# A change to a kernel

A Trainium2 kernel in raw Bass. Each change is traced through the code before it is run; then its result is given, and at the end why.

## The inputs

From the reference program:

~~~python
kernel_name = 'mk_decoder_preln_d1_seqx_r8_14fb7f'
~~~

The reference program's inputs, by name, type and shape:

~~~text
x: float32 [8, 128, 256]
ctx_2048: float32 [8, 128, 256]
mask_Bx1x2048_fk1: float32 [8, 1, 256]
L0_attn_w_qkv: float32 [768, 256]
L0_attn_w_out: float32 [256, 256]
L0_attn_w_c1: float32 [64, 256]
L0_attn_w_c2: float32 [1, 64]
L0_xattn_Wq: float32 [128, 128]
L0_xattn_bq: float32 [128]
L0_xattn_Wk: float32 [128, 128]
L0_xattn_bk: float32 [128]
L0_xattn_Wv: float32 [128, 128]
L0_xattn_bv: float32 [128]
L0_ffn_expert_bias: float32 [8]
L0_ffn_gate_w: float32 [8, 256]
L0_ffn_w1: float32 [8, 128, 256]
L0_ffn_w2: float32 [8, 256, 128]
L0_ffn_w3: float32 [8, 128, 256]
L0_ffn_sw1: float32 [128, 256]
L0_ffn_sw2: float32 [256, 128]
L0_ffn_sw3: float32 [128, 256]
~~~

## The kernel

This version passes the check below. Parts that the changes do not touch are left out, as marked.

~~~python
from contextlib import ExitStack
import concourse.bass as bass
from concourse import mybir
import numpy as np
F32 = mybir.dt.float32
BF16 = mybir.dt.bfloat16
ALU = mybir.AluOpType
ACT = mybir.ActivationFunctionType
AX = mybir.AxisListType
P = 128
B, D = 8, 256
PAIRS = B // 2
H = 16
HD1, HD2 = D // H, P // H
E = 8
# ... lines 16 to 26 left out
HALF, U = P // 2, H // 2
# ... lines 28 to 31 left out
UP0, UP1, MISC, DOWN = 4, 5, 6, 7
PV, SEL = UP0, UP1
KEY_BANK, VALUE_BANK = 2, 3
BOTH, FIRST, SECOND = slice(0, 2), slice(0, 1), slice(1, 2)
TURN0, TURN1 = PAIRS - 1, PAIRS
def columns(batches):
    return slice(P * batches.start, P * batches.stop)
class Banks:
    def __init__(self, turn, up, logits, gates, down):
# ... lines 41 to 47 stand in the diff
        return Banks(MISC, (MISC, SEL), MISC, DOWN, DOWN)
    return Banks(UP0, (UP0, UP1), UP0, DOWN, DOWN)
PAIR_BANKS = (0, 2, MISC)
SELF_BANKS = (DOWN, MISC)
# ... lines 52 to 58 stand in the diff
def wait(engine, sem, count):
    if count > 0:
        engine.wait_ge(sem, count)
def out_bank(j):
    return MISC if j else 1
def query_bank(c):
    return MISC if c else KEY_BANK
def place_bank(i, a):
    return (0, 2)[a] if i == PAIRS - 1 else SEL
# ... lines 68 to 82 left out
def decoder(nc, x, ctx_in, mask, wqkv, wout, wq, wk, wv, bq, bk, bv, ebias, gate, w13, w2,
            cos, sin, keep_qk, keep_kq, ident, lower, out):
    with ExitStack() as stack:
# ... lines 86 to 89 left out
        ps = stack.enter_context(nc.psum_tensor("ps", [P, 8, 512], F32))
# ... lines 91 to 102 left out
        id_f = sb("id_f", [P, P])
# ... lines 104 to 136 left out
        stack2 = [[sb(f"stack2_{p}{n}", [P, U, 2, D], BF16) for n in "qk"] for p in range(2)]
# ... lines 138 to 155 left out
        gates = sb("gates", [P, 2, E])
        gT = sb("gT", [E, D])
        g_bc = sb("g_bc", [P, E, D])
# ... lines 159 to 245 left out
        exp2 = sem("exp2")
# ... lines 247 to 249 left out
        x2_chain = sem("x2_chain")
# ... lines 251 to 258 left out
        gates_ready = sem("gates_ready")
        g_ps = sem("g_ps")
        gT_sb = sem("gT_sb")
        spread_ps = sem("spread_ps")
        spread_sb = sem("spread_sb")
# ... lines 264 to 266 left out
        u_ready = sem("u_ready")
# ... lines 268 to 274 left out
        def x2_read(turn):
            return 3 * turn + 2
# ... lines 277 to 285 left out
        def _(sp):
# ... lines 287 to 290 left out
            def load_masks(i):
                sp.dma_start(m_bc[:, i % 3], mask[2 * i:2 * i + 2].rearrange("a o t -> o a t").broadcast_to([P, 2, D])
# ... lines 293 to 314 left out
            def cross_mask_rows(i):
                for n in range(2):
                    for s in range(2):
                        rows = d_mrow[n, i, s].rearrange("j d a t -> (j d) (a t)").rearrange("r (o n) -> r o n", o=1)
                        sp.dma_start(stack2[i % 2][n][MASK_SLOTS[s]::STEP2].rearrange("r u a t -> r u (a t)"),
                                     rows.broadcast_to([2 * HD2, U, 2 * D])).then_inc(mask2_ld[i % 2], 16)
            def cross_max(i, a):
                sp.wait_ge(mT2_sb, 2 * i + a + 1)
                for half in range(2):
                    first = HALF * half + MAX_ROW2
                    sp.dma_start(stack2[i % 2][0][first:first + 2 * STEP2 + 1:STEP2, :, a, :],
                                 mT2[HALF * half:HALF * half + 3 * U, a, :]).then_inc(mrow2_ld[a], 16)
# ... lines 327 to 332 left out
            def gates_store(turn, batches=BOTH):
                cols = columns(batches)
                sp.wait_ge(gT_sb, turn + 1)
                sp.dma_start(d_gates[:, cols], gT[:, cols]).then_inc(g_st, 16)
            def gates_load(turn, batches=BOTH):
                cols = columns(batches)
                sp.wait_ge(g_st, 16 * (turn + 1))
                for q in range(E // 2):
                    rows = d_gates[2 * q:2 * q + 2, cols].rearrange("(o e) t -> o e t", o=1)
                    sp.dma_start(g_bc[:, 2 * q:2 * q + 2, cols],
                                 rows.broadcast_to([P, 2, cols.stop - cols.start])).then_inc(g_ld[q], 16)
# ... lines 344 to 351 left out
            def body(i, has_experts, has_self, has_next):
# ... lines 353 to 355 left out
                if has_experts:
                    gates_store(f)
                if has_next:
                    self_part(s, 1)
                if has_experts:
                    gates_load(f)
                if has_next:
                    self_part(s, 2)
                cross_max(i, 0)
# ... lines 365 to 382 left out
                cross_max(i, 1)
# ... lines 384 to 386 left out
            sp.dma_start(id_f[:], ident).then_inc(ld_ident, 16)
# ... lines 388 to 416 left out
            for i in range(1, PAIRS - 2):
                body(i, True, True, True)
            body(PAIRS - 2, True, True, False)
            cross_max(PAIRS - 1, 0)
            gates_store(PAIRS - 2)
# ... lines 422 to 429 stand in the diff
        @block.tensor
        def _(pe):
            def self_turn(j):
                pe.wait_ge(xn1_ready, j + 1)
                wait(pe, rope_read, 2 * min(j, 2))
                wait(pe, o2_sb, 2 * (j - 2))
                for k in range(KT):
                    for a in range(2):
                        mm = pe.transpose(ps[:, UP0, D * k + P * a:D * k + P * (a + 1)],
                                          xn1[:, a, P * k:P * (k + 1)], id_f[:])
                mm.then_inc(xT1_ps, 1)
            def self_project(j, n):
# ... lines 442 to 444 left out
                elif n == 1:
                    pe.wait_ge(v1_ready, j + 1)
                elif j == 1:
                    pe.wait_ge(rope_read, 1)
                elif j == 2:
                    pe.wait_ge(attn_ready, 1)
                else:
                    pe.wait_ge(x2_chain, x2_read(2 * (j - 3) + 1))
# ... lines 453 to 467 left out
            def self_max_scores(j, c):
# ... lines 469 to 473 left out
                elif c == 1:
                    if j == 0:
                        pe.wait_ge(v1_ready, 1)
                    elif j == 1:
# ... lines 478 to 497 left out
            def self_exp_scores(j, c, banks):
# ... lines 499 to 502 left out
                elif c >= len(banks):
# ... lines 504 to 513 left out
            def self_values(j, c):
# ... lines 515 to 520 left out
                for n in range(4):
                    mm = pe.matmul(ps[32 * n:32 * n + 32, DOWN, P * g:P * (g + 1)], v1[:, j % 2, a, 4 * g + n, :],
                                   prob1[:, c % 2, P * n:P * (n + 1)], start=True, stop=True)
                mm.then_inc(values1, 1)
            def self_place(j, a):
# ... lines 526 to 528 left out
                elif j == 0:
                    pe.wait_ge(rope_read, 3)
                elif j + 1 < PAIRS:
                    pe.wait_ge(rope_read, 2 * j + 3)
                else:
                    pe.wait_ge(x2_chain, x2_read(2 * (j - 2) + 1))
                for q in range(2):
                    for parity in range(2):
                        mm = pe.matmul(ps[HALF * parity:HALF * (parity + 1), (SEL, MISC)[a], D * q:D * (q + 1)],
# ... lines 538 to 566 left out
            def cross_max_scores(i, a, u, pair):
# ... lines 568 to 583 left out
                if i == PAIRS - 1:
                    if a == 0 and u == 0:
                        pe.wait_ge(mT2_sb, 2 * i)
                    elif a == 0 and u > 5:
                        pe.wait_ge(exp2, 16 * i + u - 7)
                    else:
                        pe.wait_ge(max2_done, 16 * i + U * a + u)
                elif a == 0 and u < 2:
                    wait(pe, exp2, 16 * i - 1 + u if i else 0)
                elif a == 0 or u < 5:
                    pe.wait_ge(max2_done, 16 * i + U * a + u - 1 + (a and u == 4))
                if a == 1 and u > 4 and i < PAIRS - 1:
                    pe.wait_ge(exp2, 16 * i + u - 4)
# ... lines 597 to 603 left out
            def cross_turn_max(i, a):
                pe.wait_ge(mparts2_ready, 2 * i + a + 1)
                mT = ps[:, turn_bank(i, a), :].bitcast(BF16)
                for t in range(2):
                    mm = pe.transpose(mT[:, P * t:P * (t + 1)], mparts2[:, a, t], id_b[:])
                mm.then_inc(mT2_ps, 1)
            def cross_exp_scores(i, a, u, pair):
                p = i % 2
                if u == 0:
                    pe.wait_ge(mrow2_ld[a], 32 * (i + 1))
                if i == PAIRS - 1:
                    if a == 0 and u == 0:
                        pe.wait_ge(mT2_sb, 2 * i + 1)
                    elif a == 0:
# ... lines 618 to 628 stand in the diff
                    pe.wait_ge(max2_done, 16 * i + 11)
                elif u < 5 and u != 1:
                    pe.wait_ge(max2_done, 16 * i + (13, 14, 16)[u - 2])
                elif u > 4:
                    pe.wait_ge(exp2, 16 * i + u - 1)
                for t in range(2):
                    for half in range(2):
                        rows = slice(HALF * half, HALF * (half + 1))
                        mm = pe.matmul(ps[:, PAIR_BANKS[pair] + half, D * t:D * (t + 1)],
                                       stack2[p][1][rows, u, a, P * t:P * (t + 1)],
                                       stack2[p][0][rows, u, a, :], start=True, stop=True)
                mm.then_inc(scores_b2, 1)
            def cross_values(i, a, g, t):
                if t == 0:
                    pe.wait_ge(exp2, 16 * i + U * a + 2 * g + 2)
                    if g == 0:
                        pe.wait_ge(v2_ready, i + 1)
                        if a == 1:
                            pe.wait_ge(o2_sb, 2 * i + 1)
                        elif i == 0:
                            pe.wait_ge(rope_read, 6)
                        elif i < PAIRS - 1:
                            pe.wait_ge(u_ready, 9 * i)
                        else:
                            pe.wait_ge(o2_sb, 2 * i)
                windows = v2[:, 2 * a + t].rearrange("p h c -> p (h c)")
                for n in range(4):
                    h = 4 * g + n
                    first = 32 * h - HD2 * (g % 2)
                    mm = pe.matmul(ps[32 * n:32 * n + 32, PV, D * (g // 2):D * (g // 2 + 1)],
                                   windows[:, first:first + 32], prob[:, h % 8, D * t:D * (t + 1)],
                                   start=(g % 2 == 0 and t == 0), stop=(g % 2 == 1 and t == 1), skip_group_check=True)
                if t == 1:
                    mm.then_inc(values2, 1)
            def cross_place(i, a):
                pe.wait_ge(o2_sb, 2 * i + a + 1)
                if a == 1 and i < PAIRS - 1:
                    pe.wait_ge(x2_chain, x2_read(2 * i))
                elif a == 1:
                    pe.wait_ge(exp2, 16 * PAIRS)
                elif i == PAIRS - 1:
                    pe.wait_ge(exp2, 16 * i + U)
                elif i == 0:
                    pe.wait_ge(attn_ready, 3)
                else:
                    pe.wait_ge(u_ready, 9 * i)
                for q in range(2):
                    for g in range(2):
                        mm = pe.matmul(ps[HALF * g:HALF * (g + 1), place_bank(i, a), D * q:D * (q + 1)],
                                       own2[:, q], o2[:, g, :], start=True, stop=True)
                mm.then_inc(placed2, 1)
            def experts_turn(i, batches=BOTH):
                bank, rows = banks_of(i, batches), range(batches.start, batches.stop)
                if batches == BOTH:
                    if i + 3 < PAIRS:
                        pe.wait_ge(rope_read, 2 * (i + 4))
                    elif i + 2 < PAIRS:
# ... lines 686 to 688 left out
                elif batches == FIRST:
                    pe.wait_ge(exp2, 16 * (PAIRS - 1) + U)
                else:
                    pe.wait_ge(exp2, 16 * PAIRS)
                pe.wait_ge(xn3_ready, i + 1)
                for k in range(KT):
                    for a in rows:
                        mm = pe.transpose(ps[:, bank.turn, D * k + P * a:D * k + P * (a + 1)],
                                          xn3[:, a, P * k:P * (k + 1)], id_f[:])
                mm.then_inc(xT3_ps, 1)
            def experts_score(i, batches=BOTH):
# ... lines 700 to 708 left out
            def expert_up(i, n, batches=BOTH):
                e, u, cols = ORDER[n], 9 * i + n, columns(batches)
                if n > 1:
                    pe.wait_ge(u_ready, u - 1)
                if u == 0:
                    pe.wait_ge(ld_experts, 16 * 6)
                if n == 0:
                    pe.wait_ge(ez_ready, i + 1)
                    wait(pe, u_ready, 9 * i)
                if n == 1 and batches == BOTH:
                    if i + 2 < PAIRS:
# ... lines 720 to 727 stand in the diff
                    for k in range(KT):
                        mm = pe.matmul(ps[:, banks_of(i, batches).up[n % 2], D * w + cols.start:D * w + cols.stop],
                                       w13_sb[:, e, k, w, :], xn3T[:, k, cols], start=(k == 0), stop=(k == KT - 1))
                mm.then_inc(up, 1)
            def experts_gates(i, batches=BOTH):
                pe.wait_ge(gates_ready, i + 1)
# ... lines 734 to 753 stand in the diff
                    mm = pe.matmul(ps[:, banks_of(i, batches).down, D * a:D * (a + 1)], hT[:, n % 2, P * a:P * (a + 1)],
                                   w2_sb[:, e, :], start=(n == 0 and a == batches.start), stop=(n == E),
                                   skip_group_check=True)
                mm.then_inc(down, 1)
            def body(i, has_experts, has_self, has_next):
                j, s, f = i + 1, i + 2, i - 1
                order = LEAD if i else LATE
                for step in range(9):
                    if step == 0:
                        for u in order[0]:
                            cross_max_scores(i, 0, u, u % 2)
# ... lines 765 to 768 left out
                    if has_experts and step == 0:
                        cross_place(f, 1)
                    if has_self and step > 0:
                        self_values(j, step - 1)
                    if step > 0:
                        for u in order[step]:
                            cross_max_scores(i, 0, u, u % 2)
# ... lines 776 to 789 left out
                if has_experts:
                    expert_up(f, 0)
                    experts_gates(f)
                    expert_up(f, 1)
                for k in range(E + 2):
                    if has_experts and k + 2 <= E:
                        expert_up(f, k + 2)
                    if k == 0:
                        cross_turn_max(i, 0)
# ... lines 799 to 805 left out
                    if 3 < k < 8:
                        cross_max_scores(i, 1, k - 4, k % 2)
                    if has_experts and k > 0:
                        expert_down(f, k - 1)
                for n, (kind, u, pair) in enumerate(JOBS):
                    if (kind, u) == ("exp", 1):
# ... lines 812 to 815 left out
                    if kind == "exp":
                        cross_exp_scores(i, 0, u, pair)
                        if u >= 2:
                            cross_values(i, 0, (u - 2) // 2, u % 2)
                    else:
                        cross_max_scores(i, 1, u, pair)
                    if (kind, u) == ("exp", 5):
                        cross_turn_max(i, 1)
                for t in range(2):
                    cross_values(i, 0, 3, t)
                for u in range(U + 2):
                    if u < U:
                        cross_exp_scores(i, 1, u, u % 2)
                    if has_next and u < 8:
                        self_max_scores(s, u)
                    if u >= 2:
                        cross_values(i, 1, (u - 2) // 2, u % 2)
                    if u == 2:
                        cross_place(i, 0)
                    if has_self and not has_next:
                        for n in EARLY[u]:
                            cross_max_scores(j, 0, n, 2)
# ... lines 838 to 875 left out
            cross_place(last - 1, 1)
            cross_max_scores(last, 0, 6, 0)
            cross_max_scores(last, 0, 7, 1)
            experts_turn(last - 1)
            experts_score(last - 1)
            cross_turn_max(last, 0)
            cross_max_scores(last, 1, 0, 1)
            expert_up(last - 1, 0)
            experts_gates(last - 1)
            expert_up(last - 1, 1)
# ... lines 886 to 917 stand in the diff
                if k == 0:
                    cross_place(last, 1)
                if k > 0:
                    expert_down(TURN0, k - 1, FIRST)
                if k == 4:
                    experts_turn(TURN1, SECOND)
                if k == 5:
                    experts_score(TURN1, SECOND)
# ... lines 926 to 932 stand in the diff
                if k > 0:
                    expert_down(TURN1, k - 1, SECOND)
        @block.scalar
        def _(act):
            def self_tokens(j):
                act.wait_ge(xT1_ps, j + 1)
                wait(act, up, 9 * (j - 3))
                act.copy(xn1T[:].rearrange("p k s -> p (k s)"), ps[:, UP0, :]).then_inc(xT1_sb, 1)
            def self_values_copy(j):
# ... lines 942 to 945 left out
                act.copy(v1[:, j % 2, :, :, 0:HD1], ps[:, UP0 if j else MISC, :].rearrange("p (a h d) -> p a h d", a=2, h=H)
                         ).then_inc(v1_ready, 1)
            def self_high(j):
                act.wait_ge(rope_done, 2 * j + 2)
                wait(act, stack1_ld, N_STACK1 * j)
                act.copy(parts1[:, 0], qk1[:]).then_inc(high1, 1)
            def self_mid(j):
                act.wait_ge(rest1_ready, j + 1)
                act.copy(parts1[:, 1], qk1[:]).then_inc(mid1, 1)
            def self_turn_max(j):
                act.wait_ge(mT1_ps, j + 1)
                act.copy(mT1[:], ps[0:3 * H, MISC, :].bitcast(BF16)[:, 0:D]).then_inc(mT1_sb, 1)
# ... lines 958 to 962 left out
            def self_out(j, a):
                act.wait_ge(values1, 8 * j + 4 * a + 4)
                wait(act, placed1, 2 * (j - 1) + a + 1)
                act.copy(o1[:, :, P * a:P * (a + 1)], ps[:, DOWN, :].rearrange("p (g s) -> p g s", g=4)
                         ).then_inc(o1_sb, 1)
            def turn_max(i, a):
                act.wait_ge(mT2_ps, 2 * i + a + 1)
                wait(act, mrow2_ld[a], 32 * i)
                act.copy(mT2[:, a, :], ps[:, turn_bank(i, a), :].bitcast(BF16)[:, 0:D]).then_inc(mT2_sb, 1)
            def exponential(i, a, u, pair):
                n = U * a + u
                act.wait_ge(scores_b2, 16 * i + n + 1)
                if n % 2 == 0:
                    wait(act, values2, 8 * i + n // 2 - 1)
                bank = PAIR_BANKS[pair]
                act.activation(prob[:, 2 * (u % 4):2 * (u % 4) + 2, :], ps[:, bank:bank + 2, :], ACT.Exp).then_inc(exp2, 1)
            def cross_out(i, a):
                act.wait_ge(values2, 8 * i + 4 * a + 4)
                wait(act, placed2, 2 * i + a)
                act.copy(o2[:].rearrange("p g s -> p (g s)"), ps[:, PV, :]).then_inc(o2_sb, 1)
            def cross_high(c, n):
# ... lines 984 to 988 left out
                act.copy(parts2[:, 0], qk2[:]).then_inc(high2[n], 1)
            def cross_mid(c, n):
                act.wait_ge(rest2_ready[n], c + 1)
                act.copy(parts2[:, 1], qk2[:]).then_inc(mid2[n], 1)
            def experts_tokens(i, batches=BOTH):
                cols = columns(batches)
                act.wait_ge(xT3_ps, i + 1)
                act.copy(xn3T[:, :, cols],
                         ps[:, banks_of(i, batches).turn, :].rearrange("p (k s) -> p k s", k=KT)[:, :, cols]
                         ).then_inc(xT3_sb, 1)
            def experts_logits(i, batches=BOTH):
                act.wait_ge(logits, i + 1)
                act.activation(ez[:, batches, :].rearrange("p a e -> p (a e)"),
                               ps[:, banks_of(i, batches).logits, E * batches.start:E * batches.stop], ACT.Exp, scale=-1.0
                               ).then_inc(ez_ready, 1)
            def tanh_up(i, n, batches=BOTH):
                cols = columns(batches)
# ... lines 1006 to 1011 stand in the diff
                act.copy(gT[:, cols], ps[0:E, banks_of(i, batches).gates, D + cols.start:D + cols.stop]).then_inc(gT_sb, 1)
            def body(i, has_experts, has_self, has_next):
                j, s, f = i + 1, i + 2, i - 1
                if has_experts:
                    cross_out(f, 1)
# ... lines 1017 to 1025 left out
                if has_experts:
                    experts_tokens(f)
# ... lines 1028 to 1031 left out
                if has_experts:
                    experts_logits(f)
                if has_next:
                    self_mid(s)
                if has_experts:
                    experts_gates(f)
                for k in range(E + 1):
                    if has_experts:
                        tanh_up(f, k)
                    if k == 0:
                        turn_max(i, 0)
# ... lines 1043 to 1050 left out
                for kind, u, pair in JOBS:
                    if kind == "exp":
                        exponential(i, 0, u, pair)
                    if (kind, u) == ("exp", 5):
                        turn_max(i, 1)
                cross_out(i, 0)
                for u in range(U):
                    exponential(i, 1, u, u % 2)
# ... lines 1059 to 1072 left out
            act.dma_start(bv_sb[:], bv.broadcast_to([P, P])).then_inc(ld_cross, 16)
# ... lines 1074 to 1076 left out
            act.dma_start(ebias_sb[:], ebias.broadcast_to([P, E])).then_inc(ld_gate, 16)
            act.dma_start(gate_sb[:], gate.rearrange("(k p) n -> p k n", p=P)).then_inc(ld_gate, 16)
            act.dma_start(lower_sb[:].rearrange("p e f -> p (e f)"), lower.broadcast_to([P, E * E])).then_inc(ld_gate, 16)
# ... lines 1080 to 1097 left out
            body(PAIRS - 2, True, True, False)
            last = PAIRS - 1
            cross_out(last - 1, 1)
            experts_tokens(last - 1)
            experts_logits(last - 1)
            turn_max(last, 0)
# ... lines 1104 to 1121 stand in the diff
                    cross_out(last, 1)
# ... lines 1123 to 1132 stand in the diff
        def _(pool):
            nc.gpsimd.memset(minus_half[:], -0.5).then_inc(small_fills, 1)
            def inverse_deviation(which, turn):
                pool.wait_ge(var_ready[which], turn + 1)
                nc.gpsimd.tensor_tensor(rstd[:], var_eps[:], minus_half[:], ALU.pow).then_inc(rstd_ready[which], 1)
            def self_sine(j):
                for n in range(2):
                    pool.wait_ge(rope_read, 2 * j + n + 1)
                    part = swapped[:, n, :].rearrange("p (g s) -> p g s", g=4)
                    nc.gpsimd.tensor_tensor(part, part, sin_sb[:].rearrange("p (o s) -> p o s", o=1)
                                            .broadcast_to([P, 4, P]), ALU.mult).then_inc(sin_done, 1)
            def cross_mask_values(c):
                pool.wait_ge(v2t_ready, c + 1)
                wait(pool, values2, 8 * c)
                for n in range(4):
                    keep = m_col[:, c % 3, n // 2, n % 2:n % 2 + 1].rearrange("p (o u) -> p o u", o=1)
                    ins = nc.gpsimd.tensor_tensor(v2[:, n, :, 0:HD2], v2t[:, n, :].rearrange("p (h d) -> p h d", h=H),
                                                  keep.broadcast_to([P, H, HD2]), ALU.mult)
# ... lines 1151 to 1156 left out
            def expert_product(i, n, batches=BOTH):
                u, cols = 9 * i + n, columns(batches)
                pool.wait_ge(u_ready, u + 1)
# ... lines 1160 to 1218 left out
            nc.gpsimd.tensor_copy(own1[:].rearrange("p q (n d) -> p q n d", n=4),
                                  id_f[:].rearrange("p (n q d) -> p q n d", n=4, q=2)).then_inc(owns, 1)
            for q in range(2):
                nc.gpsimd.tensor_copy(own2[:, q].rearrange("p (j n d) -> p j n d", j=2, n=4),
                                      id_f[:].rearrange("p (n q j d) -> p q j n d", n=4, q=2, j=2)[:, q]).then_inc(owns, 1)
# ... lines 1224 to 1236 left out
            inverse_deviation(0, 2)
            body(0, False, True, True)
            for i in range(1, PAIRS - 2):
                body(i, True, True, True)
            body(PAIRS - 2, True, True, False)
            cross_mask_values(PAIRS - 1)
# ... lines 1243 to 1249 stand in the diff
                if n == 3:
                    inverse_deviation(2, TURN1)
            for n in range(E + 1):
                expert_product(TURN1, n, SECOND)
        @block.vector
        def _(dve):
            v = nc.vector
            ln = [Chain(dve, s, 2) for s in (ln1_chain, ln2_chain, ln3_chain)]
            def layer_norm(which, turn, src, xn, ready, batches=BOTH):
# ... lines 1259 to 1275 left out
            def mask_rows():
# ... lines 1277 to 1295 left out
                for c in range(3):
                    src = mrow_q[:, c:c + 1, :]
                    ins = v.tensor_copy(mrow_k[:, 3 + 3 * c:6 + 3 * c, :], src.broadcast_to([B, 3, D]))
# ... lines 1299 to 1315 left out
            def self_rope(j, n):
                dve.wait_ge(proj1, 2 * j + n + 1)
                v.tensor_tensor(qk1[:, n, :].rearrange("p (g s) -> p g s", g=4),
                                ps[:, (UP1, UP0)[n], :].rearrange("p (g s) -> p g s", g=4),
                                cos_sb[:].rearrange("p (o s) -> p o s", o=1).broadcast_to([P, 4, P]), ALU.mult)
                v.stream_shuffle(swapped[:, n, :], ps[:, (UP1, UP0)[n], :], [lane ^ U for lane in range(32)]
# ... lines 1322 to 1337 left out
            def self_normalise(j, a):
                cols = slice(P * a, P * (a + 1))
                own = ps[:, (SEL, MISC)[a], :].rearrange("p (q c s) -> p q c s", q=2, c=KT)
# ... lines 1341 to 1350 left out
            x2c = Chain(dve, x2_chain, 3)
# ... lines 1352 to 1372 left out
            def cross_value_bias(c):
                dve.wait_ge(v2_proj, c + 1)
                wait(dve, v2_ready, c)
                v.tensor_tensor(v2t[:], ps[:, VALUE_BANK, :].rearrange("p (n c) -> p n c", n=4),
                                bv_sb[:].rearrange("p (o c) -> p o c", o=1).broadcast_to([P, 4, P]), ALU.add
                                ).then_inc(v2t_ready, 1)
            def cross_max(i, a, u, pair):
                bank = PAIR_BANKS[pair]
                dve.wait_ge(scores_a2, 16 * i + U * a + u + 1)
                v.tensor_reduce(max2[:, a].rearrange("p t (j u) -> p j t u", j=2)[:, :, :, u],
                                ps[:, bank:bank + 2, :].rearrange("p j (t s) -> p j t s", t=2), AX.X, ALU.max
                                ).then_inc(max2_done, 1)
            def cross_max_parts(i, a):
                dve.wait_ge(max2_done, 16 * i + U * (a + 1))
                if i == 0 and a == 0:
                    dve.wait_ge(fills2, 3)
                parts = mparts2[:, a].rearrange("p t (j r) -> p (t j) r", j=2)
                max_parts(mp2, 2 * i + a, max2[:, a].rearrange("p t (j u) -> p (t j) u", j=2),
                          mrest2[:, a].rearrange("p t (j u) -> p (t j) u", j=2),
                          [parts[:, :, U * c:U * (c + 1)] for c in range(3)], mparts2_ready)
# ... lines 1393 to 1403 left out
            def experts_norm(i, batches=BOTH):
                p = (PAIRS - 1 if batches == SECOND else i) % 3
                dve.wait_ge(x2_ready, 2 * PAIRS if batches == SECOND else 2 * i + batches.stop)
                if batches == BOTH:
                    dve.wait_ge(xT1_ps, min(i + 4, PAIRS))
                layer_norm(2, i, xr[:, p], xn3, xn3_ready, batches)
            def read_up(i, n, batches=BOTH):
                cols = columns(batches)
                dve.wait_ge(up, 9 * i + n + 1)
                wait(dve, th_ready, 9 * i + max(n - 1, 0))
                wait(dve, wu_ready, 9 * i + max(n - 1, 0))
                src = ps[:, banks_of(i, batches).up[n % 2], :].rearrange("p (w t) -> p w t", w=2)[:, :, cols]
# ... lines 1416 to 1423 stand in the diff
                    ins = v.tensor_tensor(u13[:, n % 2, :, cols], src,
                                          gate_row.broadcast_to([P, 2, cols.stop - cols.start]), ALU.mult)
                ins.then_inc(u_ready, 1)
            def hidden(i, n, batches=BOTH):
                cols = columns(batches)
# ... lines 1429 to 1433 left out
            def experts_route(i, batches=BOTH):
                b, nb = batches, batches.stop - batches.start
                dve.wait_ge(ez_ready, i + 1)
                if i == 0:
                    dve.wait_ge(ld_gate, 16 * 3)
                route.start(i)
                route.link(v.tensor_scalar(den[:, b], ez[:, b], 1.0, None, ALU.add))
                route.link(v.reciprocal(score[:, b], den[:, b]))
                route.link(v.tensor_tensor(biased[:, b], score[:, b],
                                           ebias_sb[:].rearrange("p (o e) -> p o e", o=1).broadcast_to([P, nb, E]),
                                           ALU.add))
                other = biased[:, b].rearrange("p a (o f) -> p a o f", o=1).broadcast_to([P, nb, E, E])
                own = biased[:, b].rearrange("p a (e o) -> p a e o", o=1).broadcast_to([P, nb, E, E])
                v.tensor_tensor(above[:, b], other, own, ALU.is_gt)
                route.link(v.tensor_tensor(equal[:, b], other, own, ALU.is_equal))
                route.link(v.tensor_tensor(equal[:, b], equal[:, b],
                                           lower_sb[:].rearrange("p (o e) f -> p o e f", o=1)
                                           .broadcast_to([P, nb, E, E]), ALU.mult))
                route.link(v.tensor_tensor(above[:, b], above[:, b], equal[:, b], ALU.add))
                route.link(v.tensor_reduce(rank[:, b], above[:, b], AX.X, ALU.add))
                v.scalar_tensor_tensor(gates[:, b], rank[:, b], 2.0, score[:, b], ALU.is_lt, ALU.mult
                                       ).then_inc(gates_ready, 1)
                route.end()
            def experts_finish(i, batches=BOTH):
                p = (PAIRS - 1 if batches == SECOND else i) % 3
                dve.wait_ge(down, 9 * (i + 1))
                v.scalar_tensor_tensor(xr[:, p, batches], ps[:, banks_of(i, batches).down, :]
                                       .rearrange("p (a d) -> p a d", a=2)[:, batches], 0.5,
                                       xr[:, p, batches], ALU.mult, ALU.add).then_inc(x3_ready, 1)
            def body(i, has_experts, has_self, has_next):
# ... lines 1464 to 1467 left out
                for u in range(2):
                    cross_max(i, 0, u, u % 2)
                if has_experts:
                    cross_out(f, 1)
                    experts_norm(f)
                for u in range(2, 6):
                    cross_max(i, 0, u, u % 2)
# ... lines 1475 to 1481 left out
                cross_max(i, 0, 6, 0)
                if has_experts:
                    experts_route(f)
                cross_max(i, 0, 7, 1)
                cross_max_parts(i, 0)
                if has_experts:
                    read_up(f, 0)
                if has_self:
                    self_normalise(j, 1)
                for k in range(E + 1):
                    if has_experts and k < E:
                        read_up(f, k + 1)
# ... lines 1494 to 1504 left out
                    if 3 < k < 8:
                        cross_max(i, 1, k - 4, k % 2)
                if has_experts:
                    experts_finish(f)
                for kind, u, pair in JOBS:
                    if kind == "max":
                        cross_max(i, 1, u, pair)
                cross_max_parts(i, 1)
# ... lines 1513 to 1518 left out
                if has_self and not has_next:
                    for u in range(4):
                        cross_max(j, 0, u, 2)
                cross_out(i, 0)
                if has_self and not has_next:
                    for u in range(4, 6):
                        cross_max(j, 0, u, 2)
# ... lines 1526 to 1529 left out
            v.tensor_copy(id_b[:], id_f[:]).then_inc(consts, 1)
            v.tensor_copy(keep_sb[:], keep_f[:].rearrange("p n (o s) -> p n o s", o=1).broadcast_to([P, 2, 4, P])
# ... lines 1532 to 1565 left out
            cross_out(last - 1, 1)
            experts_norm(last - 1)
            for u in (6, 7):
                cross_max(last, 0, u, u - 6)
            cross_max_parts(last, 0)
            experts_route(last - 1)
# ... lines 1572 to 1588 stand in the diff
                for k in range(E + 1):
                    if k < E:
                        read_up(turn, k + 1, batches)
                    hidden(turn, k, batches)
                    if k == 0 and batches == FIRST:
                        cross_out(PAIRS - 1, 1)
                    if k == 2 and batches == FIRST:
                        experts_norm(TURN1, SECOND)
                    if k == 7 and batches == FIRST:
                        experts_route(TURN1, SECOND)
                experts_finish(turn, batches)
def _tables():
# ... lines 1601 to 1603 left out
    cos = np.repeat(np.tile(np.cos(angle), (2, 1)), U, axis=0).astype(np.float32)
    sin = np.repeat(np.tile(np.sin(angle), (2, 1)) * sign, U, axis=0).astype(np.float32)
# ... lines 1606 to 1608 left out
    return cos, sin, keep, np.ascontiguousarray(keep.T), np.eye(P, dtype=np.float32), lower
def kernel(**inputs):
# ... lines 1611 to 1613 left out
    parity, depth, low = np.arange(2)[:, None, None], np.arange(HD1)[None, :, None], np.arange(U)[None, None, :]
# ... lines 1615 to 1617 left out
    half, pair = np.arange(2)[:, None, None], np.arange(U)[None, None, :]
# ... lines 1619 to 1634 left out
    for name, a in arrays.items():
        a = np.ascontiguousarray(a)
        feed[f"in_{name}"] = a
        args.append(nc.dram_tensor(f"in_{name}", a.shape, mybir.dt.from_np(a.dtype), kind="ExternalInput").ap())
    args.append(nc.dram_tensor("out_0", (B, P, D), F32, kind="ExternalOutput").ap())
# ... lines 1640 to 1642 left out
~~~

## The check

Each version is built for the chip and then run in the instruction-level simulator with its race detector on. The run must end, and the outputs must be finite and agree with the reference within bounds. A version can fail by a data race, a semaphore race, a deadlock, NaN or inf, wrong values, a read of memory that it has not written, or a refusal by the build. The simulator fills memory that was never written with NaN and refuses most reads of bytes that still belong to an earlier tile.

## Change 1, to the kernel above

~~~diff
--- before.py
+++ after.py
@@ -41,7 +41,7 @@
         self.turn, self.up, self.logits, self.gates, self.down = turn, up, logits, gates, down
 def banks_of(i, batches):
     if batches == FIRST:
-        return Banks(1, (SEL, 0), 1, 1, 1)
+        return Banks(1, (0, SEL), 1, None, 1)
     if batches == SECOND:
         return Banks(3, (3, MISC), 3, None, PV)
     if i == PAIRS - 2:
@@ -52,7 +52,14 @@
 JOBS = (("exp", 0, 0), ("max", 4, 1), ("exp", 1, 2), ("max", 5, 0), ("exp", 2, 1), ("max", 6, 2), ("exp", 3, 0),
         ("max", 7, 1), ("exp", 4, 1), ("exp", 5, 0), ("exp", 6, 1), ("exp", 7, 0))
 EARLY = ((0,), (1,), (2,), (3,), (), (), (), (4,), (5,), ())
-SPREAD = (DOWN, 2)
+LAST_JOBS = ((("exp", 0), ("max", 1), ("exp", 1), ("max", 2), ("exp", 2), ("max", 3)),
+             (("values", 0), ("exp", 3), ("max", 4)),
+             (("exp", 4), ("values", 1), ("max", 5)),
+             (("exp", 5), ("max", 6)),
+             (("values", 2), ("exp", 6), ("max", 7)),
+             (("exp", 7),), (("values", 3),), (), (), ())
+SPREAD = ((SEL, 1), (DOWN, 2))
+LAST_PAIR = (1, 1, 1, 2, 1, 2, 1, 2)
 LEAD = ((0, 1), (2,), (3,), (), (4,), (5,), (6,), (), (7,))
 LATE = ((), (), (), (0, 1), (), (2, 3), (4,), (5,), (6, 7))
 ORDER = (E,) + tuple(range(E))
@@ -422,8 +429,6 @@
             gates_load(PAIRS - 2)
             cross_max(PAIRS - 1, 1)
             store(PAIRS - 2)
-            gates_store(TURN0, FIRST)
-            gates_load(TURN0, FIRST)
             store_batch(TURN0, 0)
             store_batch(TURN1, 1)
             sp.wait_ge(out_st, 16 * (PAIRS + 1))
@@ -618,11 +623,11 @@
                         pe.wait_ge(exp2, 16 * i + u)
                     elif u == 0:
                         pe.wait_ge(mT2_sb, 2 * i + 2)
-                    elif u == 1:
+                    elif u == 3:
                         pe.wait_ge(x3_ready, i)
                         pe.wait_ge(u_ready, 9 * i)
                     else:
-                        pe.wait_ge(exp2, 16 * i + U + u - 1)
+                        pe.wait_ge(exp2, 16 * i + U + u - (u > 3))
                 elif a == 1:
                     pe.wait_ge(exp2, 16 * i + U + max(u - 1, 0))
                 elif u == 0:
@@ -720,8 +725,10 @@
                         pe.wait_ge(attn_ready, 2 * (i + 2) + 1)
                     else:
                         pe.wait_ge(x2_chain, x2_read(2 * i + 1))
+                if n == 0 and batches == FIRST:
+                    pe.wait_ge(x2_chain, x2_read(2 * TURN0))
                 if n == 1 and batches == FIRST:
-                    pe.wait_ge(x2_chain, x2_read(2 * TURN0))
+                    pe.wait_ge(spread_sb, 1)
                 if n == 1 and batches == SECOND:
                     pe.wait_ge(exp2, 16 * PAIRS)
                 for w in range(2):
@@ -734,20 +741,25 @@
                 for a in range(batches.start, batches.stop):
                     mm = pe.transpose(ps[0:E, banks_of(i, batches).gates, D + P * a:D + P * (a + 1)], gates[:, a, :], id_f[:])
                 mm.then_inc(g_ps, 1)
-            def gates_spread():
-                pe.wait_ge(gates_ready, TURN1 + 1)
-                pe.wait_ge(x2_chain, x2_read(2 * TURN0 + 1))
-                pe.wait_ge(exp2, 16 * PAIRS)
+            def gates_spread(i, a):
+                pe.wait_ge(gates_ready, i + 1)
+                if a == 0:
+                    pe.wait_ge(u_ready, 9 * TURN0)
+                else:
+                    pe.wait_ge(x2_chain, x2_read(2 * TURN0 + 1))
+                    pe.wait_ge(exp2, 16 * PAIRS)
                 for e in range(E):
-                    mm = pe.matmul(ps[:, SPREAD[e // 4], P * (e % 4):P * (e % 4 + 1)],
-                                   gates[:, 1, e:e + 1].broadcast_to([P, P]), id_f[:], start=True, stop=True)
+                    mm = pe.matmul(ps[:, SPREAD[a][e // 4], P * (e % 4):P * (e % 4 + 1)],
+                                   gates[:, a, e:e + 1].broadcast_to([P, P]), id_f[:], start=True, stop=True)
                     if e % 4 == 3:
                         mm.then_inc(spread_ps, 1)
             def expert_down(i, n, batches=BOTH):
                 e = ORDER[n]
                 pe.wait_ge(h_ready, 9 * i + n + 1)
-                if n == 0 and batches != SECOND:
+                if n == 0 and batches == BOTH:
                     pe.wait_ge(gT_sb, i + 1)
+                if n == 0 and batches == FIRST:
+                    pe.wait_ge(spread_sb, 2)
                 if n == 0 and batches == SECOND:
                     pe.wait_ge(o2_sb, 2 * PAIRS)
                 for a in range(batches.start, batches.stop):
@@ -886,32 +898,34 @@
             for k in range(E + 2):
                 if k + 2 <= E:
                     expert_up(last - 1, k + 2)
-                if k < 4:
-                    for u in (2 * k, 2 * k + 1):
+                for kind, u in LAST_JOBS[k]:
+                    if kind == "exp":
                         cross_exp_scores(last, 0, u, 0)
-                if 0 < k < 5:
-                    for t in range(2):
-                        cross_values(last, 0, k - 1, t)
-                if k < 7:
-                    cross_max_scores(last, 1, k + 1, 1)
-                if k == 5:
-                    cross_place(last, 0)
+                    elif kind == "max":
+                        cross_max_scores(last, 1, u, 1)
+                    else:
+                        for t in range(2):
+                            cross_values(last, 0, u, t)
                 if k > 0:
                     expert_down(last - 1, k - 1)
+                if k == 5:
+                    cross_turn_max(last, 1)
                 if k == 7:
+                    cross_place(last, 0)
+                if k > 6:
+                    cross_exp_scores(last, 1, k - 7, LAST_PAIR[k - 7])
+            for u in range(3, U + 2):
+                if u < U:
+                    cross_exp_scores(last, 1, u, LAST_PAIR[u])
+                for n in ((0, 1) if u == 3 else (u - 2,)):
+                    cross_values(last, 1, n // 2, n % 2)
+                if u == 4:
                     experts_turn(TURN0, FIRST)
-                if k == 8:
+                if u == 6:
                     experts_score(TURN0, FIRST)
-                    cross_turn_max(last, 1)
-            for u in range(U + 2):
-                if u < U:
-                    cross_exp_scores(last, 1, u, 2 if u % 2 else 1)
-                if u >= 2:
-                    cross_values(last, 1, (u - 2) // 2, u % 2)
-                if u == 3:
-                    experts_gates(TURN0, FIRST)
-                if u > 7:
-                    expert_up(TURN0, u - 8, FIRST)
+            expert_up(TURN0, 0, FIRST)
+            gates_spread(TURN0, 0)
+            expert_up(TURN0, 1, FIRST)
             for k in range(E + 2):
                 if k + 2 <= E:
                     expert_up(TURN0, k + 2, FIRST)
@@ -926,7 +940,7 @@
             for n in range(2):
                 expert_up(TURN1, n, SECOND)
                 if n == 0:
-                    gates_spread()
+                    gates_spread(TURN1, 1)
             for k in range(E + 2):
                 if k + 2 <= E:
                     expert_up(TURN1, k + 2, SECOND)
@@ -1006,6 +1020,11 @@
                 act.wait_ge(u_ready, 9 * i + n + 1)
                 wait(act, h_ready, 9 * i + max(n - 1, 0))
                 act.activation(tanh_u[:, n % 2, cols], u13[:, n % 2, 0, cols], ACT.Tanh, scale=0.5).then_inc(th_ready, 1)
+            def spread(a):
+                for q in range(2):
+                    act.wait_ge(spread_ps, 2 * a + q + 1)
+                    act.copy(g_bc[:, 4 * q:4 * q + 4, P * a:P * (a + 1)],
+                             ps[:, SPREAD[a][q], :].rearrange("p (e s) -> p e s", e=4)).then_inc(spread_sb, 1)
             def experts_gates(i, batches=BOTH):
                 cols = columns(batches)
                 act.wait_ge(g_ps, i + 1)
@@ -1104,18 +1123,21 @@
             experts_gates(last - 1)
             for k in range(E + 1):
                 tanh_up(last - 1, k)
-                if k < 4:
-                    for u in (2 * k, 2 * k + 1):
+                for kind, u in LAST_JOBS[k]:
+                    if kind == "exp":
                         exponential(last, 0, u, 0)
-                if k == 4:
+                if k == 6:
                     cross_out(last, 0)
-            experts_tokens(TURN0, FIRST)
-            experts_logits(TURN0, FIRST)
-            turn_max(last, 1)
-            for u in range(U):
-                exponential(last, 1, u, 2 if u % 2 else 1)
-                if u == 2:
-                    experts_gates(TURN0, FIRST)
+                    turn_max(last, 1)
+                if k > 6:
+                    exponential(last, 1, k - 7, LAST_PAIR[k - 7])
+            for u in range(2, U):
+                exponential(last, 1, u, LAST_PAIR[u])
+                if u == 4:
+                    experts_tokens(TURN0, FIRST)
+                if u == 6:
+                    experts_logits(TURN0, FIRST)
+            spread(0)
             for n in range(E + 1):
                 tanh_up(TURN0, n, FIRST)
                 if n == 0:
@@ -1123,10 +1145,7 @@
                 if n == 5:
                     experts_tokens(TURN1, SECOND)
                     experts_logits(TURN1, SECOND)
-            for q in range(2):
-                act.wait_ge(spread_ps, q + 1)
-                act.copy(g_bc[:, 4 * q:4 * q + 4, P:2 * P], ps[:, SPREAD[q], :].rearrange("p (e s) -> p e s", e=4)
-                         ).then_inc(spread_sb, 1)
+            spread(1)
             for n in range(E + 1):
                 tanh_up(TURN1, n, SECOND)
         @block.gpsimd
@@ -1243,7 +1262,7 @@
             inverse_deviation(2, PAIRS - 2)
             for n in range(E + 1):
                 expert_product(PAIRS - 2, n)
-                if n == 7:
+                if n == E:
                     inverse_deviation(2, TURN0)
             for n in range(E + 1):
                 expert_product(TURN0, n, FIRST)
@@ -1416,8 +1435,8 @@
                 if ORDER[n] == E:
                     ins = v.tensor_copy(u13[:, n % 2, :, cols], src)
                 else:
-                    if batches == SECOND:
-                        dve.wait_ge(spread_sb, ORDER[n] // 4 + 1)
+                    if batches != BOTH:
+                        dve.wait_ge(spread_sb, 2 * batches.start + ORDER[n] // 4 + 1)
                     else:
                         dve.wait_ge(g_ld[ORDER[n] // 2], 16 * (i + 1))
                     gate_row = g_bc[:, ORDER[n]:ORDER[n] + 1, cols]
@@ -1572,17 +1591,18 @@
             cross_max(last, 1, 0, 1)
             read_up(last - 1, 0)
             for k in range(E + 1):
-                if k < E:
+                if 0 < k < E:
+                    read_up(last - 1, k + 1)
+                for kind, u in LAST_JOBS[k]:
+                    if kind == "max":
+                        cross_max(last, 1, u, 1)
+                if k == 0:
                     read_up(last - 1, k + 1)
                 hidden(last - 1, k)
-                if k < 7:
-                    cross_max(last, 1, k + 1, 1)
-                if k == 5:
+                if k == 4:
+                    cross_max_parts(last, 1)
+                if k == 7:
                     cross_out(last, 0)
-                if k == 6:
-                    cross_max_parts(last, 1)
-                    experts_norm(TURN0, FIRST)
-            experts_route(TURN0, FIRST)
             experts_finish(last - 1)
             for turn, batches in ((TURN0, FIRST), (TURN1, SECOND)):
                 read_up(turn, 0, batches)
~~~

### Trace

1. Hunks in order.
 - `banks_of` FIRST: up banks become `(0, SEL)`, gates become None.
 - `LAST_JOBS`, `LAST_PAIR` and a two-row `SPREAD` appear.
 - SP: `gates_store(TURN0, FIRST)` and `gates_load(TURN0, FIRST)` go.
 - PE `cross_exp_scores` for the last pair, a = 1: the bank-6/7 waits move from u = 1 to u = 3, and the `exp2` counts change.
 - PE `expert_up` FIRST: the `x2_chain` wait moves to n = 0; n = 1 waits on `spread_sb`.
 - PE `gates_spread(i, a)` is generalised; `expert_down` FIRST waits on `spread_sb` 2.
 - PE tail: the schedule is driven by `LAST_JOBS`; `experts_turn(TURN0, FIRST)` moves into the a = 1 loop; `experts_gates(TURN0, FIRST)` goes.
 - ACT: `spread(a)` is new; the tail is reordered to match.
 - Pool: `inverse_deviation(2, TURN0)` moves from n = 7 to n = E.
 - DVE `read_up`: FIRST now waits on `spread_sb`.
 - DVE tail: maxima follow `LAST_JOBS`, `cross_max_parts` moves to k = 4, `cross_out(last, 0)` to k = 7; the `experts_norm(TURN0, FIRST)` and `experts_route(TURN0, FIRST)` lines go.

2. Constants: B = 8, so PAIRS = 4, last = 3, TURN0 = 3, TURN1 = 4, E = 8, U = 8. For FIRST, u starts at 9·3 = 27.

3. The `LAST_JOBS` order, k = 0. PE issues exp 0, max 1, exp 1, max 2, exp 2, max 3. Does max 1 in pair 1 (banks 2, 3) wait for its reader? It takes `pe.wait_ge(max2_done, 16 * i + U * a + u)` = 48 + 8 + 1 = 57, so max (1, 0) has been read. exp 1 waits `exp2` 49, which ACT's `exponential(last, 0, 0, 0)` supplies at its k = 0. DVE at k = 0 takes max 1, 2, 3 and then `read_up(2, 1)`; PE had already issued `expert_up(last - 1, 1)`. No cycle here.

4. Middle trip, k = 4 to 6. PE issues max 7 at k = 4; DVE reads it at its k = 4 and then `cross_max_parts(last, 1)`, whose wait is `max2_done` 64. PE's `cross_turn_max(last, 1)` at k = 5 waits `mparts2_ready` 8, and ACT's `turn_max(last, 1)` comes at k = 6. Values 3 is at PE k = 6, before ACT's `cross_out(last, 0)`, which needs `values2` 28. These progress.

5. a = 1 pairs: `LAST_PAIR = (1, 1, 1, 2, 1, 2, 1, 2)`. u = 1 waits 48 + 8 + 1 = 57, so exp of u = 0 has left banks 2, 3. u = 2 waits 58. u = 3 goes to banks 6, 7 after `x3_ready` 3 and `u_ready` 27. u = 4 waits 59 (u = 0..2 read); u = 5 waits 60, so u = 3 has been read; u = 7 waits 62. Each reuse is behind its reader. The first use of pair 1 by u = 0 waits `mT2_sb` 8, which follows all the maxima.

6. `prob` slots: n = 12 waits `values2` 24 + 5 = 29. PE issues group 0 of a = 1 at u == 3 with t = 0 and t = 1, giving 29. It needs `exp2` 58 and `o2_sb` 7, both earlier in ACT's order. This closes.

7. The new FIRST path. After exp u = 4 and its value step, PE issues `experts_turn(TURN0, FIRST)`. The FIRST branch waits `exp2` 48 + 8 = 56, then `pe.wait_ge(xn3_ready, i + 1)` = 4. Who raises `xn3_ready` to 4? The handle is passed by `experts_norm` to `layer_norm(2, i, xr[:, p], xn3, xn3_ready, batches)`. The calls are one per turn: `experts_norm(f)` in the bodies for turns 0 and 1, `experts_norm(last - 1)` for turn 2, then formerly `experts_norm(TURN0, FIRST)` at k == 6.

8. Was that last call moved rather than dropped? The DVE hunk replaces 17 old lines with 18 new lines. The new lines are: max, `read_up`, the loop with its two `read_up` sites, `LAST_JOBS`, `hidden`, `cross_max_parts` at k == 4, `cross_out` at k == 7, `experts_finish(last - 1)`, the `for turn, batches` line and `read_up(turn, 0, batches)`. None is a norm or a route. The code just after the hunk has only `experts_norm(TURN1, SECOND)` at k == 2 and `experts_route(TURN1, SECOND)` at k == 7. Unchanged left-out lines also existed beside the removed call, where turn counts had to match, so they do not supply a second one. No other hunk adds it.

9. Values at that point: three norms have run, so `xn3_ready` is 3 if each norm adds one, as the waits `i + 1` for turns 0, 1 and 2 require. PE waits for 4. The only remaining producer is `experts_norm(TURN1, SECOND)`, on DVE at k == 2 of the FIRST turn. DVE reaches it only past `read_up(TURN0, 0, FIRST)`, which waits `up` 9·3 + 0 + 1 = 28. The 28th `up` increment is `expert_up(TURN0, 0, FIRST)`, behind `experts_turn` in PE's program order. PE waits on DVE and DVE waits on PE.

10. Does Pool or ACT break the cycle? Pool at n == E calls `inverse_deviation(2, TURN0)`, waiting `var_ready[2]` 4, which the missing norm would have raised; Pool stops too. ACT at u == 4 calls `experts_tokens(TURN0, FIRST)`, waiting `xT3_ps` 4, which PE never sends. All four are blocked. The Trainium skill's page on debugging hangs names an unsatisfiable set of semaphore waits as a cause of kernel hangs.

11. The missing route is a second break on the same path: `experts_score` would lead to `ez`, but `gates_ready` would still be 3 when `gates_spread(TURN0, 0)` waits for 4. It lies beyond the first stop.

12. Remaining places. `gates` = None would matter only for FIRST in `experts_gates`, whose two calls are removed. `SPREAD[0] = (SEL, 1)` uses banks 5 and 1; SEL is also up bank 1, and n = 1 waits `spread_sb` 1, the copy out of SEL; the down bank 1 waits `spread_sb` 2. These close and are never reached.

13. Weighing: the bank reuse before the stop is ordered by `exp2`, `max2_done`, `x3_ready` and `u_ready` in the printed lines. The lost norm stops PE on every schedule at `xn3_ready` 4 versus 3. The forecast is a hang in the last-pair tail.

Verdict before the run: it deadlocks (chance of passing: 3 in 100).

### Result

The version deadlocked.

~~~text
DeadlockException: Deadlock detected!
simulate(): machine quiescent with 43 timeline(s) still parked — deadlock:
  core 0 I-2372: parked on SemWait { wait: SyncWait { sync_type: semaphore, id: 201, ant_name: Some("xn3_ready"), wait_mode: sem_ge_imm, wait_value: Some(4), wait_reg: None }, receive_overhead_ns: 29 }
  core 0 I-3088: parked on SemWait { wait: SyncWait { sync_type: semaphore, id: 202, ant_name: Some("xT3_ps"), wait_mode: sem_ge_imm, wait_value: Some(4), wait_reg: None }, receive_overhead_ns: 8 }
~~~

## Trying a fix

Steps 7 to 9 found it: I-2372 is the tensor wait for `xn3_ready` 4 in `experts_turn(TURN0, FIRST)`, and I-3088 is the ACT wait for `xT3_ps` 4. Step 11 names the missing route. Both calls must return, the route after `experts_finish(last - 1)`, because its `ez_ready` 4 needs `x3_ready` 3.

~~~diff
--- before.py
+++ after.py
@@ -1604,5 +1604,7 @@
                 if k == 7:
                     cross_out(last, 0)
+                    experts_norm(TURN0, FIRST)
             experts_finish(last - 1)
+            experts_route(TURN0, FIRST)
             for turn, batches in ((TURN0, FIRST), (TURN1, SECOND)):
                 read_up(turn, 0, batches)
~~~

At k = 7 `read_up(last - 1, 8)` has raised `u_ready` to 27, so Pool can pass its last product and serve the norm. Finish raises `x3_ready` to 3 before the route waits, so the tensor queue reaches `experts_score`. The route then raises `gates_ready` to 4 for the spread. The remaining risk is a bank conflict hidden behind the hang, chiefly the left-out `turn_bank` used earlier by `cross_turn_max(last, 1)`. The printed counts otherwise close, so a pass is expected. Chance of passing: 85 in 100.

The patched version passed the check.

The pass confirms that with both calls back the run ends clean; it was not run on a chip. The patch cures the fault and keeps the change's schedule. Nothing tested the norm's place at k == 7 alone. The message names no engine; the engines are read from the code, where the only printed waits for `xn3_ready` and `xT3_ps` stand in the tensor queue's `experts_turn` and ACT's `experts_tokens`. That Pool "can pass its last product", and that `experts_score` feeds `ez_ready`, rest partly on left-out lines.

## Why change 1 failed

The rule is from the code: a count wait needs an increment that is not queued behind the waiter. Before the change `experts_norm(TURN0, FIRST)` and `experts_route(TURN0, FIRST)` stood in DVE's order ahead of `read_up(TURN0, 0, FIRST)`. By the code the semaphore could not reach its count on a chip either, and the Trainium skill's page on debugging hangs lists unsatisfiable waits as a hang cause; not run there.

The trace in hindsight. The forecast was right. Steps 7 to 9 decided it.

Step 8 is false in "replaces 17 old lines with 18 new lines": those are the hunk's spans with context. It removes 8 lines and adds 9, and the list there mixes in context lines such as `experts_finish(last - 1)`. Its finding that no norm or route is added holds.

The bodies of `layer_norm` and `experts_score` are left out, so one `xn3_ready` per norm, `var_ready` in step 10 and the `ez` link in step 11 are inferred.

Step 11's second fault, the lost route, is real by the printed `gates_ready` lines. The failing run stopped before it. The patched version restores the route together with the norm, so no run showed it alone.

To carry over. When a rewrite of one engine's schedule moves calls around, match each removed producer call against the wait that remains on the other engines, and count whether its next increment sits behind the waiter.
